# A change to a kernel

A Trainium2 kernel in Tile. Each change is traced through the code before it is run; then its result is given, and at the end why.

## The inputs

The reference program's inputs, by name, type and shape:

~~~text
x: float32 [4, 1024, 1024]
fside_BxSxS_0: float32 [4, 1024, 1024]
cond_512: float32 [4, 256]
L0_cond_w: float32 [1024]
L0_cond_u: float32 [1024]
L0_ffn_weight: float32 [1024, 1024]
L0_ffn_bias: float32 [1024]
~~~

## The kernel

This version passes the check below.

~~~python
from contextlib import ExitStack
import math
import concourse.bass as bass
import concourse.tile as tile
from concourse import mybir
from concourse.masks import make_identity
from concourse._compat import with_exitstack
F32 = mybir.dt.float32
F32R = mybir.dt.float32r
AF = mybir.ActivationFunctionType
ALU = mybir.AluOpType
AX = mybir.AxisListType
E30 = math.exp(30.0)
G_MIN = 2.0**-40
F32_MAX = 3.4028234663852886e38
@with_exitstack
def kernel_body(
    ctx: ExitStack,
    tc: tile.TileContext,
    x: bass.AP,
    kv: bass.AP,
    time_emb: bass.AP,
    w: bass.AP,
    u: bass.AP,
    weight: bass.AP,
    bias: bass.AP,
    out: bass.AP,
):
    nc = tc.nc
    P = 128
    B, T, C = x.shape
    TD = time_emb.shape[1]
    NT = T // P
    NC = C // P
    H = 512
    NH = T // H
    PER = H // P
    const = ctx.enter_context(tc.tile_pool(name="const", bufs=1))
    gpool = ctx.enter_context(tc.tile_pool(name="gpool", bufs=3 * NC))
    rows = ctx.enter_context(tc.tile_pool(name="rows", bufs=2))
    gate_rows = ctx.enter_context(tc.tile_pool(name="gate_rows", bufs=3))
    resid = ctx.enter_context(tc.tile_pool(name="resid", bufs=2))
    work = ctx.enter_context(tc.tile_pool(name="work", bufs=2))
    eu_pool = ctx.enter_context(tc.tile_pool(name="eu_pool", bufs=3))
    own = ctx.enter_context(tc.tile_pool(name="own", bufs=2))
    den_pool = ctx.enter_context(tc.tile_pool(name="den_pool", bufs=3))
    num_pool = ctx.enter_context(tc.tile_pool(name="num_pool", bufs=3))
    ps_c = ctx.enter_context(tc.tile_pool(name="ps_c", bufs=1, space=bass.MemoryType.PSUM))
    ps_k = ctx.enter_context(tc.tile_pool(name="ps_k", bufs=1, space=bass.MemoryType.PSUM))
    ps_g = ctx.enter_context(tc.tile_pool(name="ps_g", bufs=1, space=bass.MemoryType.PSUM))
    ps_o = ctx.enter_context(tc.tile_pool(name="ps_o", bufs=2, space=bass.MemoryType.PSUM))
    ps_t = ctx.enter_context(tc.tile_pool(name="ps_t", bufs=1, space=bass.MemoryType.PSUM))
    k_rows = {}
    sg_rows = {}
    x_res = {}
    x_pairs = {}
    k_ps = {}
    sg_ps = {}
    dens = {}
    nums = {}
    eus = {}
    euks = {}
    gated = {}
    inits = {}
    prods = {}
    z_sb = {}
    turned = {}
    w_rows = {}
    def log_exp_tables():
        nc.scalar.preload_act_table_set("natural_log_exp_and_others")
    def column_block(t, g):
        b, cc = divmod(g, NC)
        return t[b, :, cc * P : (cc + 1) * P].rearrange("(n p) c -> p n c", p=P)
    def load_k(g):
        t = rows.tile([P, NT, P], F32, tag="k_rows", name=f"k_rows_{g}")
        nc.sync.dma_start(out=t, in_=column_block(kv, g))
        k_rows[g] = t
    def load_gate(g):
        t = gate_rows.tile([P, NT, P], F32, tag="sg_rows", name=f"sg_rows_{g}")
        nc.sync.dma_start(out=t, in_=column_block(x, g))
        sg_rows[g] = t
    def act_gate(g):
        nc.scalar.activation(sg_rows[g], sg_rows[g], AF.Sigmoid)
    def group(q):
        b, r = divmod(q, NH * NC)
        h, oc = divmod(r, NC)
        return b, h, oc
    def pair_of(t, q):
        b, h, oc = group(q)
        return t[b, h * H : (h + 1) * H, oc * P : (oc + 2) * P].rearrange(
            "(n p) c -> p n c", p=P
        )
    def hold(q, t):
        x_pairs[q] = t
        x_res[q], x_res[q + 1] = t[:, :, :P], t[:, :, P:]
    def stage(q):
        t = resid.tile([P, PER, 2 * P], F32, tag="x_res", name=f"staged_{q}")
        hold(q, t)
    def store(q):
        nc.sync.dma_start(out=pair_of(out, q), in_=x_pairs[q])
    def add_x(b, n):
        rows = slice(n * P, (n + 1) * P)
        nc.gpsimd.dma_start(
            out=out[b, rows, :], in_=x[b, rows, :], accum_op=ALU.add, max_dma_last_dim=8192
        )
    def column(tag, *shape):
        return const.tile([P, *shape], F32, tag=tag, name=tag)
    ident = column("ident", P)
    make_identity(nc, ident)
    setup = own.tile([P, T], F32, tag="euk", name="setup")
    wub_rows = setup[: 3 * NC, :P]
    ones = setup[:B, P : 2 * P]
    emb = setup[:B, 2 * P : 2 * P + TD]
    tf_col = const.tile([B, 1], F32, tag="tf_col", name="tf_col")
    tf_diag = const.tile([B, B], F32, tag="tf_diag", name="tf_diag")
    wub = column("wub", 3, NC)
    bias_col = wub[:, 2, :]
    half = column("half", B)
    neg_s = column("neg_s", B)
    ew = column("ew", NC)
    dec0 = column("dec0", NC)
    decay = column("decay", B, NC)
    gain = column("gain", B, NC)
    inv_g = column("inv_g", B, NC)
    ln_g = column("ln_g", B, NC)
    u_g = column("u_g", B, NC)
    top = column("top", B, NC)
    floor = column("floor", B, NC)
    bank = ps_c.tile([P, H], F32, tag="bank", name="bank")
    decay_ps = bank[:, : B * NC].rearrange("p (b n) -> p b n", n=NC)
    edge = column("edge", B, NC)
    def scalars_of_batches():
        nc.vector.memset(ones, 1.0)
        nc.vector.tensor_reduce(tf_col, emb, AX.X, ALU.add)
        nc.scalar.activation(tf_col, tf_col, AF.Sigmoid)
        log_exp_tables()
        nc.vector.tensor_scalar(tf_diag, ident[:B, :B], tf_col, None, ALU.mult)
        tf = ps_t.tile([P, B], F32, tag="turned", name="tf")
        nc.tensor.matmul(tf, ones, tf_diag, start=True, stop=True)
        return tf
    def scalars_of_channels():
        wub_ps = ps_g.tile([P, T], F32, tag="sgT", name="wub_ps")
        nc.tensor.transpose(wub_ps[:, : 3 * NC], wub_rows, ident[: 3 * NC, : 3 * NC])
        nc.vector.tensor_copy(wub, wub_ps[:, : 3 * NC].rearrange("p (i n) -> p i n", n=NC))
        nc.scalar.activation(ew, wub[:, 0, :], AF.Exp)
        nc.scalar.activation(dec0, ew, AF.Exp, scale=-1.0)
    def over_batches(t):
        return t.unsqueeze(1).to_broadcast([P, B, NC])
    def scalars_of_both(tf):
        nc.vector.tensor_scalar(half, tf, 0.5, 0.5, ALU.mult, ALU.add)
        nc.vector.tensor_mul(
            decay, over_batches(dec0), half.unsqueeze(2).to_broadcast([P, B, NC])
        )
        nc.vector.tensor_scalar(gain, decay, -1.0, 1.0, ALU.mult, ALU.add)
        nc.vector.scalar_tensor_tensor(gain, decay, 1.0, gain, ALU.add, ALU.mult)
        nc.vector.tensor_scalar(gain, gain, G_MIN, None, ALU.max)
        nc.scalar.activation(ln_g, gain, AF.Ln)
        nc.vector.tensor_copy(decay_ps, decay)
        nc.vector.reciprocal(inv_g, gain)
        nc.vector.tensor_sub(u_g, over_batches(wub[:, 1, :]), ln_g)
        nc.vector.tensor_scalar(top, inv_g, E30, None, ALU.mult)
        nc.vector.tensor_mul(edge, decay, inv_g)
    def scalars_needed_late(tf):
        nc.vector.tensor_scalar(floor, inv_g, 1e-8, None, ALU.mult)
        nc.vector.tensor_scalar(neg_s, tf, -0.2, -0.8, ALU.mult, ALU.add)
        nc.vector.tensor_scalar(neg_s, neg_s, 1.0 / C, None, ALU.mult)
    wT = const.tile([P, NC, C], F32R, tag="wT", name="wT")
    alpha = const.tile([P, NC], F32, tag="alpha", name="alpha")
    out_scale = column("out_scale", B, NC)
    shift = const.tile([P, 1], F32, tag="shift", name="shift")
    def load_weight(oc):
        wr = resid.tile([P, C], F32, tag="x_res", name=f"w_rows_{oc}")
        nc.sync.dma_start(out=wr, in_=weight[oc * P : (oc + 1) * P, :])
        w_rows[oc] = wr
    def prepare_weight(oc):
        wr = w_rows[oc]
        for h in range(NC // PER):
            tr = ps_o.tile([P, PER, P], F32, tag="po", name=f"wtr_{oc}_{h}")
            for j in range(PER):
                ic = h * PER + j
                nc.tensor.transpose(tr[:, j, :], wr[:, ic * P : (ic + 1) * P], ident)
            nc.scalar.activation(
                wT[:, h * PER : (h + 1) * PER, oc * P : (oc + 1) * P],
                tr,
                AF.Sign,
                scale=2.0**100,
                bias=shift,
            )
        nc.scalar.activation(wr, wr, AF.Abs, accum_out=alpha[:, oc : oc + 1])
    def out_scales():
        for b in range(B):
            nc.scalar.activation(
                out_scale[:, b, :], alpha, AF.Copy, scale=neg_s[:, b : b + 1]
            )
    def pe_transpose_k(g):
        kT = ps_k.tile([P, T], F32, tag="kT", name=f"kT_{g}")
        for s in range(NT):
            nc.tensor.transpose(kT[:, s * P : (s + 1) * P], k_rows[g][:, s, :], ident)
        k_ps[g] = kT
    def pe_transpose_gate(g):
        t = ps_g.tile([P, T], F32, tag="sgT", name=f"sgT_{g}")
        for s in range(NT):
            nc.tensor.transpose(t[:, s * P : (s + 1) * P], sg_rows[g][:, s, :], ident)
        sg_ps[g] = t
    def act_exponentials(g):
        b, cc = divmod(g, NC)
        den = den_pool.tile([P, T], F32, tag="den", name=f"den_{g}")
        nc.scalar.activation(den, k_ps[g], AF.Exp)
        dens[g] = den
    def act_own_exponentials(g):
        b, cc = divmod(g, NC)
        eu = eu_pool.tile([P, T], F32, tag="eu", name=f"eu_{g}")
        nc.scalar.activation(eu, k_ps[g], AF.Exp, bias=u_g[:, b, cc : cc + 1])
        eus[g] = eu
    def pool_clamp(g):
        nc.gpsimd.tensor_scalar(dens[g], dens[g], E30, 0.0, ALU.min, ALU.max)
    def dve_numerator_terms(g):
        num = num_pool.tile([P, T], F32, tag="num", name=f"num_{g}")
        nc.vector.scalar_tensor_tensor(num, dens[g], E30, k_ps[g], ALU.min, ALU.mult)
        nums[g] = num
    def dve_own_terms(g):
        b, cc = divmod(g, NC)
        euk = own.tile([P, T], F32, tag="euk", name=f"euk_{g}")
        nc.vector.scalar_tensor_tensor(
            euk, eus[g], top[:, b, cc : cc + 1], k_ps[g], ALU.min, ALU.mult
        )
        euks[g] = euk
    def decay_row(g):
        b, cc = divmod(g, NC)
        return decay_ps[:, b, cc : cc + 1].to_broadcast([P, T])
    def forward(g, t):
        nc.vector.tensor_tensor_scan(t, decay_row(g), t, 0.0, ALU.mult, ALU.add)
    def act_edge(g, t, which):
        b, cc = divmod(g, NC)
        init = work.tile([P, 1], F32, tag=which, name=f"{which}_{g}")
        nc.scalar.activation(
            init, t[:, T - 1 :], AF.Copy, scale=edge[:, b, cc : cc + 1]
        )
        inits[g, which] = init
    def backward(g, t, which):
        back = t[:, ::-1]
        nc.vector.tensor_tensor_scan(
            back, decay_row(g), back, inits[g, which], ALU.mult, ALU.add
        )
    def dma_own_numerator(g):
        nc.gpsimd.dma_start(out=nums[g], in_=euks[g], accum_op=ALU.add)
    def dve_denominator(g, ts=slice(0, T)):
        b, cc = divmod(g, NC)
        nc.vector.scalar_tensor_tensor(
            dens[g][:, ts], eus[g][:, ts], top[:, b, cc : cc + 1], dens[g][:, ts],
            ALU.min, ALU.add,
        )
    def floor_den(g, ts=slice(0, T), engine=nc.gpsimd):
        b, cc = divmod(g, NC)
        engine.tensor_scalar(
            dens[g][:, ts], dens[g][:, ts], F32_MAX, floor[:, b, cc : cc + 1],
            ALU.min, ALU.max,
        )
    def act_log(g, ts=slice(0, T)):
        b, cc = divmod(g, NC)
        nc.scalar.activation(
            eus[g][:, ts], dens[g][:, ts], AF.Ln, scale=gain[:, b, cc : cc + 1]
        )
    def act_reciprocal(g, ts=slice(0, T)):
        b, cc = divmod(g, NC)
        rec = eus[g][:, ts]
        nc.scalar.activation(
            rec, rec, AF.Exp, scale=-1.0, bias=ln_g[:, b, cc : cc + 1]
        )
    def den_product(g, ts=slice(0, T), engine=nc.gpsimd):
        engine.tensor_mul(dens[g][:, ts], dens[g][:, ts], eus[g][:, ts])
    def num_product(g, ts=slice(0, T), engine=nc.gpsimd):
        engine.tensor_mul(nums[g][:, ts], nums[g][:, ts], eus[g][:, ts])
    def dve_newton_gate(g, ts=slice(0, T)):
        den = dens[g][:, ts]
        nc.vector.scalar_tensor_tensor(
            den, den, -2.0, sg_ps[g][:, ts], ALU.add, ALU.mult
        )
    def gated_product(g, ts=slice(0, T), engine=nc.gpsimd):
        engine.tensor_mul(nums[g][:, ts], dens[g][:, ts], nums[g][:, ts])
    def act_hi(g, h):
        t = gpool.tile([P, 2, H], F32R, tag="gated", name=f"gated_{g}_{h}")
        nc.scalar.copy(t[:, 0, :], nums[g][:, h * H : (h + 1) * H])
        gated[divmod(g, NC) + (h,)] = t
    def lo_part(g, h, engine=nc.gpsimd):
        t = gated[divmod(g, NC) + (h,)]
        engine.tensor_sub(
            t[:, 1, :], nums[g][:, h * H : (h + 1) * H], t[:, 0, :].bitcast(F32)
        )
    def pe_product(q, blocks):
        b, h, oc = group(q)
        if q not in prods:
            prods[q] = ps_o.tile([P, H], F32, tag="po", name=f"po_{q}")
        for cc in blocks:
            for i in range(2):
                nc.tensor.matmul(
                    prods[q],
                    wT[:, cc, oc * P : (oc + 1) * P],
                    gated[b, cc, h][:, i, :],
                    start=(cc == 0 and i == 0),
                    stop=(cc == NC - 1 and i == 1),
                )
    def act_scale(q):
        b, h, oc = group(q)
        one = slice(oc, oc + 1)
        z = work.tile([P, H], F32, tag="z", name=f"z_{q}")
        nc.scalar.activation(
            z, prods[q], AF.Identity, scale=out_scale[:, b, one], bias=bias_col[:, one]
        )
        z_sb[q] = z
    def pe_turn(q):
        t = ps_t.tile([P, PER, P], F32, tag="turned", name=f"turned_{q}")
        for s in range(PER):
            nc.tensor.transpose(t[:, s, :], z_sb[q][:, s * P : (s + 1) * P], ident)
        turned[q] = t
    wide = {}
    x_rows = {}
    last = B - 1
    def load_x_rows(n, pool, tag):
        t = pool.tile([P, C], F32, tag=tag, name=f"x_rows_{n}")
        nc.sync.dma_start(out=t, in_=x[last, n * P : (n + 1) * P, :])
        x_rows[n] = t
    def pe_spread(column_of, bank, part):
        for j in range(PER):
            oc = part * PER + j
            nc.tensor.matmul(
                bank[:, j * P : (j + 1) * P],
                column_of(oc).to_broadcast([P, P]),
                ident,
                start=True,
                stop=True,
            )
    def pe_wide_product(n, part, blocks):
        h, s = divmod(n, PER)
        for cc in blocks:
            for i in range(2):
                nc.tensor.matmul(
                    wide[n, part],
                    gated[last, cc, h][:, i, s * P : (s + 1) * P],
                    wT[:, cc, part * H : (part + 1) * H],
                    start=(cc == 0 and i == 0),
                    stop=(cc == NC - 1 and i == 1),
                )
    def dve_add_bias(n):
        nc.vector.tensor_add(x_rows[n], x_rows[n], bias_rows)
    def columns(part):
        return slice(part * H, (part + 1) * H)
    def leave_wide(n, part):
        t = work.tile([P, H], F32, tag="z", name=f"wide_{n}_{part}")
        nc.vector.tensor_mul(t, wide[n, part], alpha_rows[:, columns(part)])
        xs = x_rows[n][:, columns(part)]
        nc.vector.tensor_add(xs, xs, t)
    def store_wide(n, part):
        rows = out[last, n * P : (n + 1) * P, columns(part)]
        nc.sync.dma_start(out=rows, in_=x_rows[n][:, columns(part)])
    def finish_wide(n):
        dve_add_bias(n)
        nc.sync.dma_start(out=out[last, n * P : (n + 1) * P, :], in_=x_rows[n])
    def act_leave(q):
        if q % 2 == 0:
            stage(q)
        nc.scalar.copy(x_res[q], turned[q])
        if q % 2 == 1:
            store(q - 1)
    steps = B * NC
    lag = NC + 1
    front, back = range(NC // 2), range(NC // 2, NC)
    parts = {g: [[] for _ in range(5)] for g in range(steps)}
    for g in range(lag, steps - NC + 1):
        q = 2 * (g - lag)
        parts[g][:4] = [(q, front)], [(q, back)], [(q + 1, front)], [(q + 1, back)]
    q = 2 * NH * NC
    pieces = [(i, part) for i in range(q, q + NH * NC) for part in (front, back)]
    for i, piece in enumerate(pieces):
        g, part = divmod(i + 4, 5)
        parts[steps - NC + g][part] = [piece]
    g = steps - NC + 1
    parts[g][0] = [(q, range(NC // 2, NC - 1))]
    parts[g][1].insert(0, (q, range(NC - 1, NC)))
    adds = {g: [] for g in range(steps + 1)}
    for b in range(B - 1):
        for n in range(NT):
            adds[min((b + 1) * NC + NC - 1 + n, steps)].append((b, n))
    with tc.manual_schedule():
        load_k(0)
        nc.sync.dma_start(out=emb, in_=time_emb)
        for i, v in enumerate((w, u, bias)):
            nc.sync.dma_start(
                out=wub_rows[i * NC : (i + 1) * NC, :],
                in_=v.rearrange("(n c) -> n c", c=P),
            )
        load_k(1)
        load_gate(0)
        load_gate(1)
        load_weight(0)
        nc.vector.memset(shift, 2.0**-60)
        tf = scalars_of_batches()
        scalars_of_channels()
        pe_transpose_k(0)
        act_exponentials(0)
        scalars_of_both(tf)
        act_own_exponentials(0)
        dve_numerator_terms(0)
        fresh, ready, scaled, leaving = [], [], [], []
        def product(pieces):
            for q, blocks in pieces:
                pe_product(q, blocks)
                if blocks[-1] == NC - 1:
                    fresh.append(q)
        def done():
            while fresh:
                ready.append(fresh.pop(0))
        def scale():
            while ready:
                scaled.append(ready.pop(0))
                act_scale(scaled[-1])
        def turn():
            if scaled:
                leaving.append(scaled.pop(0))
                pe_turn(leaving[-1])
        def leave():
            if leaving:
                act_leave(leaving.pop(0))
        for g in range(steps):
            b, cc = divmod(g, NC)
            final = g == steps - 1
            if g + 2 < steps:
                load_k(g + 2)
                load_gate(g + 2)
            if g + 1 < NC:
                load_weight(g + 1)
            if g == NC:
                out_scales()
            if final:
                for n in range(2):
                    load_x_rows(n, rows, "k_rows")
                for n in range(2, 4):
                    load_x_rows(n, gate_rows, "sg_rows")
            if g > 0:
                dve_denominator(g - 1)
                dma_own_numerator(g - 1)
            for i in adds[g]:
                add_x(*i)
            scale()
            done()
            if g > 1:
                act_hi(g - 2, 0)
                act_hi(g - 2, 1)
            product(parts[g][0])
            turn()
            if g > 0:
                floor_den(g - 1)
                act_log(g - 1)
            pool_clamp(g)
            if g > 1:
                lo_part(g - 2, 0)
                lo_part(g - 2, 1)
            forward(g, nums[g])
            act_edge(g, nums[g], "edge_num")
            if g > 0:
                act_reciprocal(g - 1)
                den_product(g - 1)
            dve_own_terms(g)
            scale()
            done()
            leave()
            if b == 0:
                prepare_weight(cc)
            if not final:
                pe_transpose_k(g + 1)
                act_exponentials(g + 1)
                act_own_exponentials(g + 1)
            scale()
            product(parts[g][1])
            turn()
            if final:
                alpha_rows = den_pool.tile([P, C], F32, tag="den", name="alpha_rows")
                for part in range(2):
                    spread = ps_o.tile([P, H], F32, tag="po", name=f"spread_{part}")
                    pe_spread(
                        lambda oc: out_scale[:, last, oc : oc + 1], spread, part
                    )
                    nc.scalar.copy(alpha_rows[:, part * H : (part + 1) * H], spread)
                early = ps_k.tile([P, 2, H], F32, tag="kT", name="early_k")
                for part in range(2):
                    wide[0, part] = early[:, part, :]
                pe_wide_product(0, 0, range(NC - 2))
            if g == 0:
                scalars_needed_late(tf)
            backward(g, nums[g], "edge_num")
            if final:
                dma_own_numerator(g)
            if g > 0:
                num_product(g - 1)
            forward(g, dens[g])
            act_edge(g, dens[g], "edge_den")
            leave()
            done()
            scale()
            product(parts[g][2])
            if g > 0:
                dve_newton_gate(g - 1)
            if g > 0 and not final:
                gated_product(g - 1)
            gates = (g + 1, g + 2) if cc % 2 == 1 and not final else ()
            if g == 0:
                gates = (0, 1)
            for i in gates:
                act_gate(i)
            if gates:
                log_exp_tables()
            pe_transpose_gate(g)
            product(parts[g][3])
            turn()
            if parts[g][4]:
                done()
            product(parts[g][4])
            if final:
                pe_wide_product(0, 1, range(NC - 2))
            leave()
            backward(g, dens[g], "edge_den")
            if not final:
                dve_numerator_terms(g + 1)
        g = steps - 1
        bias_rows = own.tile([P, C], F32, tag="euk", name="bias_rows")
        nc.sync.dma_start(out=bias_rows, in_=bias.unsqueeze(0).to_broadcast([P, C]))
        load_x_rows(4, gate_rows, "sg_rows")
        halves = [slice(h * H, (h + 1) * H) for h in range(NH)]
        for i in adds[steps]:
            add_x(*i)
        for part in range(2):
            wide[1, part] = ps_o.tile([P, H], F32, tag="po", name=f"early_o_{part}")
            pe_wide_product(1, part, range(NC - 2))
        wide[2, 0] = ps_t.tile([P, H], F32, tag="turned", name="early_t")
        pe_wide_product(2, 0, range(NC - 2))
        wide[2, 1] = bank
        pe_wide_product(2, 1, range(NC - 2))
        for ts in halves:
            dve_denominator(g, ts)
        for ts in halves:
            floor_den(g, ts, nc.vector)
            act_log(g, ts)
        for ts in halves:
            act_reciprocal(g, ts)
        gated_product(g - 1, engine=nc.vector)
        for h in range(NH):
            act_hi(g - 1, h)
        for h, ts in enumerate(halves):
            den_product(g, ts, nc.vector)
            num_product(g, ts, nc.vector)
            dve_newton_gate(g, ts)
            gated_product(g, ts, nc.vector)
            act_hi(g, h)
            lo_part(g - 1, h, nc.vector)
            lo_part(g, h, nc.vector)
        for n in range(5, NT):
            load_x_rows(n, eu_pool, "eu")
        waiting = [(n, part) for n in range(3) for part in range(2)]
        for cc in (NC - 2, NC - 1):
            for i in waiting:
                pe_wide_product(*i, [cc])
        for i in waiting:
            leave_wide(*i)
        early = ps_g.tile([P, 2, H], F32, tag="sgT", name="early_g")
        for part in range(2):
            wide[3, part] = early[:, part, :]
            pe_wide_product(3, part, range(NC))
        for n in range(3):
            finish_wide(n)
        for part in range(2):
            leave_wide(3, part)
        finish_wide(3)
        for n in range(4, NT):
            dve_add_bias(n)
            for part in range(2):
                wide[n, part] = ps_o.tile([P, H], F32, tag="po", name=f"po_{n}_{part}")
                pe_wide_product(n, part, range(NC))
                leave_wide(n, part)
                store_wide(n, part)
_INS = [
    'x', 'fside_BxSxS_0', 'cond_512', 'L0_cond_w', 'L0_cond_u', 'L0_ffn_weight', 'L0_ffn_bias'
]
_OUTS = [((4, 1024, 1024), 'float32')]
def kernel(**inputs):
    import numpy as _np
    import concourse.bacc as _bacc
    import concourse.tile as _tile
    from concourse import mybir as _mybir
    from concourse.bass_utils import run_bass_kernel_spmd as _run
    nc = _bacc.Bacc("TRN2", target_bir_lowering=False, num_devices=1)
    arrays, args = {}, []
    for name in _INS:
        a = _np.ascontiguousarray(inputs[name])
        arrays[f"in_{name}_dram"] = a
        args.append(nc.dram_tensor(f"in_{name}_dram", a.shape, _mybir.dt.from_np(a.dtype), kind="ExternalInput").ap())
    for i, (shape, dtype) in enumerate(_OUTS):
        dt = _mybir.dt.from_np(_np.dtype(dtype))
        args.append(nc.dram_tensor(f"out_{i}_dram", shape, dt, kind="ExternalOutput").ap())
    with _tile.TileContext(nc) as tc:
        kernel_body(tc, *args)
    r = _run(nc, [arrays], core_ids=[0])
    got = tuple(r.results[0][f"out_{i}_dram"] for i in range(len(_OUTS)))
    return got[0]
~~~

## The check

Each version is built for the chip and then run in the instruction-level simulator with its race detector on. The run must end, and the outputs must be finite and agree with the reference within bounds. A version can fail by a data race, a semaphore race, a deadlock, NaN or inf, wrong values, a read of memory that it has not written, or a refusal by the build. The simulator fills memory that was never written with NaN and refuses most reads of bytes that still belong to an earlier tile. Tile gives a tile its slot at its first write; tiles of one tag take their slots in the order in which the code first writes them, while other ready work may be reordered; a deadlock over slots is found when the kernel is built. The race detector takes semaphore waits and drains, with what follows from them, as order. Queue order serves between TensorE's matmuls and transposes, except in the row-tile case below; on another engine it does not order a compute instruction's write after an earlier compute instruction's read, whatever the distance. It also counts as data races, when nothing orders them, two engines on one PSUM bank and 32-partition quadrant, reads included; two matmuls from different row tiles of one tiling mode into one bank and quadrant; and two Pool instructions in which different Q7 cores both read or both write the same 16 partitions, the cores being counted from each operand's start partition. A wait on an engine's compute instruction covers its earlier compute instructions. Most reads of SBUF or PSUM bytes last written under another tensor's name are refused, padding included.

## Change 1, to the kernel above

~~~diff
--- before.py
+++ after.py
@@ -320,18 +320,30 @@
         t = pool.tile([P, C], F32, tag=tag, name=f"x_rows_{n}")
         nc.sync.dma_start(out=t, in_=x[last, n * P : (n + 1) * P, :])
         x_rows[n] = t
-    def pe_spread(column_of, bank, part):
-        for j in range(PER):
-            oc = part * PER + j
-            nc.tensor.matmul(
-                bank[:, j * P : (j + 1) * P],
-                column_of(oc).to_broadcast([P, P]),
-                ident,
-                start=True,
-                stop=True,
-            )
+    alpha_dram = nc.dram_tensor("alpha_of_last", (C,), F32, kind="Internal").ap()
+    def store_alpha():
+        nc.sync.dma_start(
+            out=alpha_dram.rearrange("(n p) -> p n", p=P), in_=out_scale[:, last, :]
+        )
+    def load_along_rows(pool, tag, name, values):
+        t = pool.tile([P, C], F32, tag=tag, name=name)
+        nc.sync.dma_start(out=t, in_=values.unsqueeze(0).to_broadcast([P, C]))
+        return t
+    def open_wide(n, part):
+        if n == 2:
+            wide[2, 0] = ps_t.tile([P, H], F32, tag="turned", name="wide_t")
+            wide[2, 1] = bank
+        elif n in (0, 3):
+            pool, tag = (ps_k, "kT") if n == 0 else (ps_g, "sgT")
+            t = pool.tile([P, 2, H], F32, tag=tag, name=f"wide_{n}")
+            wide[n, 0], wide[n, 1] = t[:, 0, :], t[:, 1, :]
+        else:
+            t = ps_o.tile([P, H], F32, tag="po", name=f"wide_{n}_{part}")
+            wide[n, part] = t
     def pe_wide_product(n, part, blocks):
         h, s = divmod(n, PER)
+        if (n, part) not in wide:
+            open_wide(n, part)
         for cc in blocks:
             for i in range(2):
                 nc.tensor.matmul(
@@ -431,7 +443,9 @@
                 load_weight(g + 1)
             if g == NC:
                 out_scales()
+                store_alpha()
             if final:
+                alpha_rows = load_along_rows(den_pool, "den", "alpha_rows", alpha_dram)
                 for n in range(2):
                     load_x_rows(n, rows, "k_rows")
                 for n in range(2, 4):
@@ -447,6 +461,8 @@
                 act_hi(g - 2, 0)
                 act_hi(g - 2, 1)
             product(parts[g][0])
+            if final:
+                pe_wide_product(1, 0, range(NC - 3))
             turn()
             if g > 0:
                 floor_den(g - 1)
@@ -472,19 +488,12 @@
                 act_own_exponentials(g + 1)
             scale()
             product(parts[g][1])
+            if final:
+                pe_wide_product(1, 0, range(NC - 3, NC - 2))
+                pe_wide_product(0, 0, range(NC - 2))
             turn()
             if final:
-                alpha_rows = den_pool.tile([P, C], F32, tag="den", name="alpha_rows")
-                for part in range(2):
-                    spread = ps_o.tile([P, H], F32, tag="po", name=f"spread_{part}")
-                    pe_spread(
-                        lambda oc: out_scale[:, last, oc : oc + 1], spread, part
-                    )
-                    nc.scalar.copy(alpha_rows[:, part * H : (part + 1) * H], spread)
-                early = ps_k.tile([P, 2, H], F32, tag="kT", name="early_k")
-                for part in range(2):
-                    wide[0, part] = early[:, part, :]
-                pe_wide_product(0, 0, range(NC - 2))
+                pe_wide_product(1, 1, range(NC - 2))
             if g == 0:
                 scalars_needed_late(tf)
             backward(g, nums[g], "edge_num")
@@ -522,19 +531,13 @@
             if not final:
                 dve_numerator_terms(g + 1)
         g = steps - 1
-        bias_rows = own.tile([P, C], F32, tag="euk", name="bias_rows")
-        nc.sync.dma_start(out=bias_rows, in_=bias.unsqueeze(0).to_broadcast([P, C]))
+        bias_rows = load_along_rows(own, "euk", "bias_rows", bias)
         load_x_rows(4, gate_rows, "sg_rows")
         halves = [slice(h * H, (h + 1) * H) for h in range(NH)]
         for i in adds[steps]:
             add_x(*i)
         for part in range(2):
-            wide[1, part] = ps_o.tile([P, H], F32, tag="po", name=f"early_o_{part}")
-            pe_wide_product(1, part, range(NC - 2))
-        wide[2, 0] = ps_t.tile([P, H], F32, tag="turned", name="early_t")
-        pe_wide_product(2, 0, range(NC - 2))
-        wide[2, 1] = bank
-        pe_wide_product(2, 1, range(NC - 2))
+            pe_wide_product(2, part, range(NC - 2))
         for ts in halves:
             dve_denominator(g, ts)
         for ts in halves:
@@ -561,9 +564,7 @@
                 pe_wide_product(*i, [cc])
         for i in waiting:
             leave_wide(*i)
-        early = ps_g.tile([P, 2, H], F32, tag="sgT", name="early_g")
         for part in range(2):
-            wide[3, part] = early[:, part, :]
             pe_wide_product(3, part, range(NC))
         for n in range(3):
             finish_wide(n)
@@ -573,7 +574,6 @@
         for n in range(4, NT):
             dve_add_bias(n)
             for part in range(2):
-                wide[n, part] = ps_o.tile([P, H], F32, tag="po", name=f"po_{n}_{part}")
                 pe_wide_product(n, part, range(NC))
                 leave_wide(n, part)
                 store_wide(n, part)
~~~

### Trace

1. The diff, hunk by hunk.
 - `pe_spread` goes. New: the DRAM tensor `alpha_of_last` (C,), `store_alpha`, `load_along_rows`, `open_wide`; `pe_wide_product` opens its own bank.
 - g == NC: `store_alpha()` follows `out_scales()`.
 - Final step: `alpha_rows` (tag "den") is loaded by DMA at its start.
 - After `product(parts[g][0])`: wide (1,0), blocks 0..4, tag "po".
 - After `product(parts[g][1])`: (1,0) block 5 and (0,0) blocks 0..5 (tag "kT"); after `turn()`, (1,1) blocks 0..5.
 - Tail: `bias_rows` comes through the helper; explicit tiles for n = 1, 2, 3 and 4..7 go, since `open_wide` makes them.

2. Sizes: B=4, T=C=1024, NC=NT=8, H=512, NH=2, PER=4, steps=32. The 32 pieces of batch 2 (q 32..47) run from `parts[24][4]` to `parts[31][0]`. At g=30: part 2 (46, front), part 3 (46, back), part 4 (47, front). At g=31: part 0 (47, back), the rest empty.

3. Are the alpha values the same? The old code multiplied a broadcast column by `ident`, so column j*128+m received `out_scale[m, last, oc]`. The new store sends `out_scale[p, last, n]` to `alpha_dram[n*128+p]`, and the load repeats the 1024 values on 128 partitions. The indices match for n=0, 4 and 7.

4. Is `out_scale` complete at the store? `prepare_weight(7)` writes the last `alpha` column at g=7. `neg_s` is written at g=0. `out_scales()` at g=8 writes batch 3 before `store_alpha()`, and the DMA reads a tracked SBUF tile. No later write touches `out_scale`. All 1024 DRAM elements are written, so no NaN remains there.

5. Does anything order the DRAM write before the DRAM read at g=31? Both are on sync, and the Trainium skill's DMA page says that the same queue does not order them; the completion semaphore must. `alpha_dram` comes from `nc.dram_tensor`, as `out` does. On `out`, `store(q)` from sync is followed by `add_x`, an accumulating DMA from gpsimd on the same rows, with no hand-written wait. That pair could not pass a race detector unless dependencies were tracked on DRAM tensors made by this call. The same read-after-write tracking covers `alpha_dram`.

6. Is the store's shape legal? Source [128, 8] fp32 in SBUF, partitions from dim 0. Destination steps are 1 over p and 128 elements over n, so the last dim is strided. The DMA page in the Trainium skill describes this as one descriptor per element: 1024 data descriptors over 16 engines, 64 each, far under 65,535. It is slow but described as legal. No printed line shows whether the builder wants a special permission for such a pattern, so some risk stays.

7. Slot of `alpha_rows`. Tag "den" has 3 slots; dens 0..31 precede it, `den_31` being written at g=30. Tile 32 takes the slot of `den_29`. Its last access is `gated_product(29)` at g=30, already in the program. `den_30` and `den_31` hold the other two. The DMA blocks sync only until that gpsimd instruction ends, and that instruction does not wait for any later sync load. Nothing is first written under "den" afterwards.

8. Slots of "po", two of them. Tile 46 is first written at g=30 part 2, tile 47 at g=30 part 4, so `wide_1_0` needs 46 released. Run the lists: after part 3, fresh=[46]; `if parts[g][4]: done()` makes ready=[46]; at g=31 the first `scale()` issues `act_scale(46)`, before `wide_1_0` is written. Could the PE wait cyclically? `act_scale(46)` needs only the finished 46 product and a "z" slot. "z" has two slots, and z_44's turn was issued earlier. That wait ends.

9. `wide_1_1` needs 47 released. `product(parts[31][0])` gives fresh=[47]; `done()` after `dve_own_terms` makes ready=[47]; the `scale()` before `product(parts[g][1])` issues `act_scale(47)`. `turn()` then issues `pe_turn(47)`, into "turned", whose tile 46 was read by `act_leave(46)` at the intervening `leave()`. `wide_1_1` comes after all of them.

10. Gated inputs for the early blocks. Blocks 0..4 are g=24..28: hi and lo of 28 are issued at g=30. Block 5 is g=29: `act_hi(29)` stands before part 0 of g=31, and `lo_part(29)` after `pool_clamp(31)`. Block 5 of (1,0) stands after part 1, so after both; leaving it out of the first call is what makes this right. (0,0) and (1,1) also come after `lo_part(29)`.

11. Does gpsimd reach `lo_part(29)` without needing a later PE result? Its queue holds the accumulate DMA of 30, `add_x`, `floor_den(30)` and `pool_clamp(31)`. They need `num_30` and `euk_30`, the denominator of 30, stored outputs and `den_31`. An `add_x` reads rows whose stores came earlier in the program. No later matmul is among these.

12. "kT", one slot: `kT_31` is read by both exponentials and `dve_numerator_terms(31)` at g=30, and by `dve_own_terms(31)` at g=31, which precedes `wide_0`. The tile's two halves are separate banks, so the start flags of (0,0) and (0,1) do not clear each other.

13. n=2: `open_wide(2, 0)` sets both halves, "turned" and `bank`; the (2,1) call finds its key. `bank` holds `decay_ps`, last read by `backward(31, dens)`, which precedes the tail calls. "turned" 47 is read by `act_leave(47)` after its turn. n=3 takes "sgT" after `dve_newton_gate(31)`. n=4..7 take "po" after `leave_wide(1, ·)`.

14. Accumulation: for n=0..2 every pair receives 0..5 once (1,0 as 0..4 plus 5), then 6 and 7 in the waiting loop. start occurs only at cc=0, stop only at cc=7, and each pair has its own bank. Total PSUM stays 1+2+2+2+1 = 8 banks; SBUF does not grow.

15. Names: the PSUM tile `wide_1_0` and the "z" tile in `leave_wide` share a name string, as do those for n=4..7. Do they share bytes? They are separate tile objects, one in PSUM and one in SBUF, so no read crosses. How the builder treats equal names is not printed; it is a small remaining risk.

16. Weighing: no fault follows from the printed lines. The riskiest new access is the broadcast read of `alpha_dram`, closed by DRAM dependency tracking as the `out` store and accumulate pair requires. The strided store and the repeated names leave some chance of a build refusal. The forecast is a pass.

Verdict before the run: it passes the check (chance of passing: 79 in 100).

### Result

The version passed the check.

## Why change 1 passed

A near version read memory that it had not written, or went out of bounds:

~~~text
RuntimeError: Attempt to read data for sbuf tensor gated_29_0_3257 (id: 421) accessed memory that's potentially conflicting with
  - gated_18_0_1974 (line 282, id: 272)
~~~

From that version to this one:

~~~diff
--- before.py
+++ after.py
@@ -465,6 +465,4 @@
                 pe_wide_product(1, 0, range(NC - 3))
             turn()
-            if final:
-                pe_wide_product(0, 0, range(NC - 2))
             if g > 0:
                 floor_den(g - 1)
@@ -491,7 +489,9 @@
             scale()
             product(parts[g][1])
+            if final:
+                pe_wide_product(1, 0, range(NC - 3, NC - 2))
+                pe_wide_product(0, 0, range(NC - 2))
             turn()
             if final:
-                pe_wide_product(1, 0, range(NC - 3, NC - 2))
                 pe_wide_product(1, 1, range(NC - 2))
             if g == 0:
~~~

The place most easily broken is block 5 of a wide product in the final step. At g = 31, block 5 is g = 29, and for n = 0 and 1 (h = 0) it reads both halves of `gated_29_0`. `act_hi(g - 2, 0)` writes half 0 before `product(parts[g][0])`. `lo_part(g - 2, 0)` writes half 1 later, after `pool_clamp(g)`. The matmul takes both halves through `gated[last, cc, h][:, i, ...]`.

The near version called `pe_wide_product(0, 0, range(NC - 2))` right after the first `turn()`, before `lo_part`. In program order half 1 was still unwritten, so no dependency made the PE wait. Its slot, one of 24 in `gpool`, still held an older tile. The message names exactly that: `gated_29_0` read over bytes of `gated_18_0`.

Both versions stop the early call of (1, 0) at `range(NC - 3)`, blocks 0 to 4, whose last `lo_part` was issued at g = 30. What repairs the fault is the move of (0, 0). In the passing version block 5 of (1, 0), and all of (0, 0), come after `product(parts[g][1])`, behind both writes. The deciding rule comes from the message together with the check: most reads, this matmul's among them, must follow, in the code, the write of those bytes under that tile's name.

On a chip. No chip run of this version is shown, and a pass in the simulator leaves that open.

The trace in hindsight. The forecast was right. Step 10 decided it: it placed `act_hi(29)` before part 0, `lo_part(29)` after `pool_clamp(31)`, and said of block 5 that "leaving it out of the first call is what makes this right". The near run left block 5 out of that call too, and failed because (0, 0) read it before `lo_part(29)`, which bears out the step's remark that (0, 0) comes after `lo_part(29)`. Step 16 ranked the `alpha_dram` read as riskiest, whereas the near run failed at block 5.

Step 5 inferred DRAM tracking from the `out` store and accumulate pair. Steps 6 and 15 left builder behaviour open. The pass settles these for the check: the strided store builds, the repeated names do no harm, and the DRAM write and read are ordered.

To carry over. When matmuls are moved earlier and read a tile filled in halves by different engines, check for each block that every half's write stands before the read in the code, not just the first half's.
